# A change to a kernel

A Trainium2 kernel in raw Bass. Each change is traced through the code before it is run; then its result is given, and at the end why.

## The inputs

The reference program's inputs, by name, type and shape:

~~~text
x: float32 [3125, 256]
src: int32 [53125]
dst: int32 [53125]
L0_gnn_w: float32 [1]
L0_gnn_W1: float32 [64, 256]
L0_gnn_W2: float32 [32, 64]
L0_gnn_W3: float32 [256, 32]
L0_mix_Wq: float32 [256, 256]
L0_mix_Wkv: float32 [512, 256]
L0_mix_Wproj: float32 [256, 256]
L0_mix_bproj: float32 [256]
L0_ffn_router_w: float32 [8, 256]
L0_ffn_w1: float32 [8, 256, 256]
L0_ffn_b1: float32 [8, 256]
L0_ffn_w2: float32 [8, 256, 256]
L0_ffn_b2: float32 [8, 256]
~~~

## The kernel

This version passes the check below. Parts that the changes do not touch are left out, as marked.

~~~python
from contextlib import ExitStack
import concourse.bass as bass
import concourse.mybir as mybir
from concourse.alu_op_type import AluOpType as ALU
F32, F16, BF16 = mybir.dt.float32, mybir.dt.float16, mybir.dt.bfloat16
F32R = mybir.dt.float32r
I32, U32 = mybir.dt.int32, mybir.dt.uint32
ACT = mybir.ActivationFunctionType
AX_X = mybir.AxisListType.X
N, D = 3125, 256
NE = 53125
TP = 125
NT = N // TP
J = 5
G = NT // J
EC = NE // TP
P = 128
H1, H2 = 64, 32
NX = 8
HD = 32
NH = D // HD
EPS = 1e-5
MAGIC = 12582912.0
CB = 2 * TP
ROW = D + 6
PART, WIDE = ROW, ROW + D
TOKEN, NEXT, W_LOW, W_HIGH, MEAN, SPAN = range(D, D + 6)
W = 5
NG = N // W
NB = NG // TP
GT = TP // W
CODE = 16384
KW = 126
BLOCKS = [(0, 4), (4, 8), (8, 12), (12, 16), (16, 20), (20, 24), (24, 25)]
NBLK = len(BLOCKS)
MC = 31
ROUT = [(0, 3), (3, 8), (8, 13), (13, 17), (17, 22), (22, 25)]
NR = len(ROUT)
NOW = 17
LATE = NT - NOW
BLOCK = 4
NOW_PAIRS = [((0, 4), (8, 12)), ((4, 8), (12, 16))]
UNITS = 3 * NT
BEHIND = 3
EARLY_COUNTS = {21: (0,), 22: (1, 2), 23: (3, 4), 24: (5, 6)}
XB = 8
NCH = 2 * MC
CAP = 27 * TP
FRONT = 2 * TP
NULLS = MC - -(-N // P)
RR = NX * CAP + NULLS * P
NOWHERE = 65536.0
# ... lines 53 to 56 left out
def build(nc, a, out):
    ztab = nc.dram_tensor("ztab", (N, 3 * H1), BF16, kind="Internal").ap()
    codes = nc.dram_tensor("codes", (NE, 1), F32, kind="Internal").ap()
    xs = nc.dram_tensor("xs", (RR + (P - TP) * NT, ROW), F32, kind="Internal").ap()
    xs_next = nc.dram_tensor("xs_next", (RR, WIDE), F32, kind="Internal").ap()
    with ExitStack() as ctx:
        def sb(name, shape, dt=F32):
            return ctx.enter_context(nc.sbuf_tensor(name, shape, dt))
        def sem(name):
            return ctx.enter_context(nc.semaphore(name))
        bank = [ctx.enter_context(nc.psum_tensor(f"bank{i}", [P, 512], F32)) for i in range(8)]
        agg = bank[0:3]
        lg_ps = bank[3]
        m0, m1, h0, h1 = bank[4:8]
        y0, y1, spare = bank[0:3]
        spread_ps, mix_ps = h0, h1
        ctx_ps = (lg_ps[:, CTX0:CTX0 + D + 1], spare[:, 0:D + 1])
        setup_ps = m1
        den_ps = h0[0:TP, CB:CB + NH]
        xt_ps, hid_ps, y_ps = (y0, y1), (m0, m1), (h0, h1)
        class Region:
            def __init__(self, name, words):
                self.t, self.at, self.words = sb(name, [P, words]), 0, words
            def restart(self, at=0):
                self.at = at
                return self
            def take(self, rows, n, dt=F32):
                words = n if dt in (F32, I32) else (n + 1) // 2
                v = self.t[0:rows, self.at:self.at + words]
                self.at += words
                assert self.at <= self.words
                return v if dt == F32 else v.bitcast(dt)[:, 0:n]
# ... lines 89 to 95 left out
        HOME = LATE * P // 2
        def homes(region, at, n):
            region.restart(at)
            return [region.take(P, LATE * P, BF16).rearrange("p (t n) -> p t n", t=LATE) for _ in range(n)]
# ... lines 100 to 153 left out
        WROW = 4 * D + 2
# ... lines 155 to 201 left out
        before = sb("before", [TP, TP], BF16)
# ... lines 203 to 298 left out
        span_done, top_done, slot_known = sem("span_done"), sem("top_done"), sem("slot_known")
        sent, landed, spare_rows = sem("sent"), sem("landed"), sem("spare_rows")
        xch_in = [sem(f"xch_in{s}") for s in range(XB)]
        added = [sem(f"added{s}") for s in range(XB)]
# ... lines 303 to 305 left out
        def half_of(tile):
            return tile // (2 * BLOCK) if tile < NOW - 1 else 0 if tile < NOW else (tile - NOW) // BLOCK
        def column(tile):
            if tile < NOW - 1:
                return tile % (2 * BLOCK) * TP
            return 3 * BLOCK * TP if tile < NOW else (2 * BLOCK + (tile - NOW) % BLOCK) * TP
        def rows_of(tile):
            return half_of(tile) * H1, (half_of(tile) + 1) * H1
        def sum_out(tile, n):
            first, end = rows_of(tile)
            if tile == NOW - 1:
                return lg_ps[first:end, 0:n * TP]
            at = column(tile) % (BLOCK * TP)
            return agg[column(tile) // (BLOCK * TP)][first:end, at:at + n * TP]
        def extra_of(g):
            lo, hi = ROUT[g]
            return hi - 1 if (hi - lo) % 2 else hi
        def quad_of(tile):
            g = [lo <= tile < hi for lo, hi in ROUT].index(True)
            lo = ROUT[g][0]
            slot = sum((end - start) // 2 for start, end in ROUT[:g])
            q, at = (2, slot) if tile == extra_of(g) else ((tile - lo) % 2, slot + (tile - lo) // 2)
            return slice(q * H2, (q + 1) * H2), at
        def by_token(tile):
            g = [lo <= tile < hi for lo, hi in ROUT].index(True)
            lo = ROUT[g][0]
            if tile == extra_of(g):
                return lg_ps[0:TP, D:2 * D]
            j = tile - lo
            return (y0, y1)[j % 2][0:TP, j // 2 * D:(j // 2 + 1) * D]
        def copies_to(g):
            return sum(3 if hi - lo == J else 2 for lo, hi in ROUT[:g])
        def turned_to(g):
            return sum(2 if hi - lo == J else 1 for lo, hi in ROUT[:g])
        def pos_from(lo, hi):
            return h1[0:TP, lo * 2 * NX:hi * 2 * NX]
        def h2_at(lo, hi, step=1):
            return h2T.rearrange("p (s n) -> p s n", n=TP)[:, lo:hi:step, :]
        def ps_at(ps, lo, hi, step=1):
            return ps[:, 0:4 * TP].rearrange("p (s n) -> p s n", n=TP)[:, lo:hi:step, :]
        def count_bank(n):
            return m1 if n < NBLK else (m0, m1)[(n - NBLK) % 2]
        block = ctx.enter_context(nc.Block())
        @block.sync
        def _(sp):
            def load_x(g):
                tiles = a["x"].rearrange("(g t p) d -> g p t d", p=TP, g=G)[g]
                sp.dma_start(xb[0:112, g * J:(g + 1) * J, :], tiles[0:112]).then_inc(x_in[g], 16)
                sp.dma_start(xb[112:TP, g * J:(g + 1) * J, :], tiles[112:TP]).then_inc(x_in[g], 16)
# ... lines 355 to 416 left out
            def load_chunk(c):
                at = sp.value_load(row_of[0:1, c:c + 1], min_val=0, max_val=RR - P)
                if c >= XB:
                    sp.wait_ge(added[c % XB], c // XB * 16)
                if c < MC:
                    sp.dma_start(xch[:, c % XB, 0:ROW], xs[bass.ds(at, P), :]).then_inc(xch_in[c % XB], 16)
                else:
                    sp.wait_ge(landed, sp.value_load(need_of[0:1, c - MC:c - MC + 1], min_val=1, max_val=MC))
                    sp.dma_start(xch[:, c % XB, :], xs_next[bass.ds(at, P), :]).then_inc(xch_in[c % XB], 16)
            sp.wait_ge(table_done, 1)
            sp.wait_ge(nulls_stored, (2 + 2 * NX) * 16)
            sp.wait_ge(sent, NT * 16)
            for c in range(NCH):
                load_chunk(c)
# ... lines 431 to 433 left out
        def _(pool):
# ... lines 435 to 490 left out
            def keep(t):
                pool.wait_ge(xn_done, t + 1)
                nc.gpsimd.tensor_scalar(xb[:, t, :], xb[:, t, :], rstd1[:, t:t + 1], shift[:, t:t + 1], ALU.mult,
                                        ALU.add).then_inc(xn_added, 1)
# ... lines 495 to 566 left out
            def send(t):
                nc.gpsimd.indirect_dma_start(xs, bass.IndirectOffsetOnAxis(slot_i[:, t, 0:1], 0),
                                             rows[:, t, :], None).then_inc(sent, 16)
            pool.wait_ge(spare_rows, 16)
            for g, (lo, hi) in enumerate(ROUT):
# ... lines 572 to 576 left out
            def hand_on(c):
                pool.wait_ge(ys_done, c + 1)
                nc.gpsimd.indirect_dma_start(xs_next, bass.IndirectOffsetOnAxis(to_row[:, c:c + 1], 0),
                                             xch[:, c % XB, :], None, bounds_check=RR - 1, oob_is_err=False
                                             ).then_inc(added[c % XB], 16)
            def write_rows(c):
                pool.wait_ge(ys_done, c + 1)
                nc.gpsimd.indirect_dma_start(out, bass.IndirectOffsetOnAxis(to_row[:, c:c + 1], 0),
                                             xch[:, c % XB, PART:WIDE], None, bounds_check=N - 1, oob_is_err=False
                                             ).then_inc(added[c % XB], 16)
            def pass_on(c):
                pool.wait_ge(added[c % XB], (c // XB + 1) * 16)
                pool.sem_inc(landed, 1)
# ... lines 590 to 598 left out
        def _(act):
# ... lines 600 to 606 left out
            def copy_transposed(t):
                act.wait_ge(t1_ready, t + 1)
                if t >= 2:
                    act.wait_ge(q_ready, t - 1)
                nc.scalar.copy(xnT[:, t % 2, :, :], m0[:, 0:CB].rearrange("p (k n) -> p k n", k=2)
                               ).then_inc(t1_copied, 1)
            def read_projections(t):
# ... lines 614 to 656 left out
            act.wait_ge(g2_ready, 1)
            nc.scalar.activation(h2_at(0, 3)[0:64], ps_at(m0, 0, 3)[0:64], ACT.Relu)
            nc.scalar.activation(h2_at(0, 2)[64:96], ps_at(m0, 0, 2)[64:96], ACT.Relu).then_inc(h2_act, 1)
            def late_first():
                act.wait_ge(agg_ready, 2)
                nc.scalar.activation(h1T[:, 2 * BLOCK * TP:3 * BLOCK * TP], agg[2][:, 0:BLOCK * TP], ACT.Relu
                                     ).then_inc(h1_done, 1)
            def late_second():
                act.wait_ge(g2_ready, 4)
                nc.scalar.activation(h2_at(7, 10)[0:64], ps_at(spare, 0, 3)[0:64], ACT.Relu)
                nc.scalar.activation(h2_at(7, 10, 2)[64:96], ps_at(spare, 0, 3, 2)[64:96], ACT.Relu).then_inc(h2_act, 1)
            def token_scale(g):
                lo, hi = ROUT[g]
# ... lines 670 to 677 left out
            def normalize_tokens(g):
                lo, hi = ROUT[g]
                act.wait_ge(shift2_done, g + 1)
                for j in range(hi - lo):
                    nc.scalar.activation(xb[:, lo + j, :], x2[:, g % 3, j, :], ACT.Identity,
                                         scale=rstd2[:, g % 2, j:j + 1], bias=shift2[:, g % 2, j:j + 1]).then_inc(tk_done, 1)
            def copy_tokens(g):
# ... lines 685 to 689 left out
                if g == 0:
                    act.wait_ge(late_in[0], (NT + 1) // 2 * 16)
                    act.wait_ge(late_in[1], NT // 2 * 16)
                for k, ps in enumerate((m0, m1)):
                    nc.scalar.copy(tkT[:, g % 2, k, 0:wide], ps[:, 0:wide]).then_inc(tkT_done, 1)
                if n == J:
# ... lines 696 to 713 left out
            def copy_x(c):
                act.wait_ge(xt_ready, c + 1)
                if c >= 2:
                    act.wait_ge(hid_ready, c - 1)
                nc.scalar.copy(xT[:, c % 2, :], xt_ps[c % 2][:, 0:D]).then_inc(xT_done, 1)
            def gelu(c):
                act.wait_ge(hid_ready, c + 1)
                act.wait_ge(w_copied, c + 1)
                if c >= 2:
                    act.wait_ge(y_ready, c - 1)
                for f in range(2):
                    last = nc.scalar.activation(hT[:, c % 2, f * P:(f + 1) * P], hid_ps[c % 2][:, f * P:(f + 1) * P],
                                                ACT.Gelu, bias=wc[:, c % 3, 4 * D + f:4 * D + f + 1])
                last.then_inc(gelu_done, 1)
            def restore(c):
                s = c % XB
                nc.scalar.activation(turn[:, c:c + 1], xch[:, s, W_LOW:W_LOW + 1], ACT.Tanh).then_inc(restored, 1)
                nc.scalar.activation(xch[:, s, PART:WIDE], xch[:, s, 0:D], ACT.Identity,
                                     scale=xch[:, s, SPAN:SPAN + 1], bias=xch[:, s, MEAN:MEAN + 1]).then_inc(restored, 1)
# ... lines 733 to 742 left out
        def _(dve):
            step = [0]
            def link(ins):
                step[0] += 1
                ins.then_inc(dve_step, 1)
                dve.wait_ge(dve_step, step[0])
            def moments(t0, t1, first):
                for t in range(t0, t1):
                    if t % J == 0:
                        dve.wait_ge(x_in[t // J], 32)
                    last = nc.vector.bn_stats(stats[:, t, :], xb[:, t, :])
                link(last)
                for t in range(first, t1):
                    last = nc.vector.bn_aggr(mv[:, t, :], stats[:, t, :])
                return last
            def shifts(t0, t1, n):
                dve.wait_ge(std_done, n)
                link(nc.vector.reciprocal(rstd[:, t0:t1], std[:, t0:t1]))
                nc.vector.tensor_scalar(rstd1[:, t0:t1], rstd[:, t0:t1], 1.0, None, ALU.add)
                nc.vector.scalar_tensor_tensor(shift[:, t0:t1], mv[:, t0:t1, 0], -1.0, rstd[:, t0:t1], ALU.mult,
                                               ALU.mult).then_inc(shift_done, 1)
                dve.wait_ge(shift_done, n)
            def normalize(t):
                if t >= 4:
                    dve.wait_ge(ctx_used, t - 3)
                nc.vector.tensor_scalar(xn[:, t % 4, 0:D], xb[:, t, :], rstd[:, t:t + 1], shift[:, t:t + 1],
                                        ALU.mult, ALU.add).then_inc(xn_done, 1)
            def queries(t):
                s = t % 2
                dve.wait_ge(q_read, t + 1)
                nc.vector.scalar_tensor_tensor(qp_all[:, t, :], eq[:, s, :], 1.0, rq[:, s, :], ALU.min, ALU.add
                                               ).then_inc(qp_done, 1)
            def keys_of(t):
                s = t % 2
                dve.wait_ge(k_read, t + 1)
                nc.vector.scalar_tensor_tensor(kb[:, s, :], ek[:, s, :], 1.0, rk[:, s, :], ALU.min, ALU.add
                                               ).then_inc(k_done, 1)
            def split_sources():
                dve.wait_ge(edges_in, 32)
                nc.vector.tensor_scalar(rnd, dst[:], 1.0 / W, 0.5 / W - 0.5, ALU.mult, ALU.add)
                link(nc.vector.tensor_scalar(local[:], src, 1.0 / TP, 0.5 / TP - 0.5, ALU.mult, ALU.add))
                nc.vector.tensor_scalar(gid, rnd, MAGIC, -MAGIC, ALU.add, ALU.add)
                link(nc.vector.tensor_scalar(tile_of[:], local[:], MAGIC, -MAGIC, ALU.add, ALU.add))
            def start_codes():
                link(nc.vector.scalar_tensor_tensor(code, dst[:], float(P), src, ALU.mult, ALU.add))
                nc.vector.scalar_tensor_tensor(local[:], tile_of[:], -float(TP), src, ALU.mult, ALU.add)
                link(nc.vector.scalar_tensor_tensor(code, gid, float(CODE - P * W), code, ALU.mult, ALU.add))
            def finish_codes():
                nc.vector.scalar_tensor_tensor(code, tile_of[:], float(W * P - TP), code, ALU.mult, ALU.add
                                               ).then_inc(codes_done, 1)
                dve.wait_ge(pool_set, 1)
                nc.vector.tensor_scalar(diag, ident[0:TP, 0:TP], gid[:, 0:1], None, ALU.mult).then_inc(diag_done, 1)
# ... lines 795 to 804 left out
            def compare_rows(second):
                for b in range(NB)[3:] if second else range(3):
                    dve.wait_ge(rows_in[b], 16)
                    last = nc.vector.tensor_scalar(below[:, b, :], dst_rows[:, b, :], group_dst[:, b:b + 1], None,
                                                   ALU.is_lt)
                return last
            def find_starts():
                dve.wait_ge(below_done, 1)
                link(nc.vector.tensor_reduce(ahead[:], below, AX_X, ALU.add))
                link(nc.vector.scalar_tensor_tensor(start_f[:], row_f[:], float(EC), ahead[:], ALU.mult, ALU.add))
                nc.vector.tensor_scalar(start_i[:], start_f[:], float(NE - P), None, ALU.min).then_inc(start_done, 1)
# ... lines 816 to 853 left out
            def columns(v, t, n):
                return v[:, t * GT:(t + 1) * GT, :].rearrange("p c (a u) -> p c a u", a=1).to_broadcast(
                    [P, GT, n // 2, 2])
            def counting(n):
                return iota16[:, 0:n].rearrange("p (a m u) -> p a m u", a=1, u=2).to_broadcast([P, GT, n // 2, 2])
            def key_onehots(t):
                if t >= 2:
                    dve.wait_ge(chunk_ready, NBLK * (t - 1))
                nc.vector.tensor_tensor(koh[:, t % 2, :, :].rearrange("p c (m u) -> p c m u", u=2), counting(KW),
                                        columns(keys, t, KW), ALU.is_equal).then_inc(koh_done, 1)
            def local_onehots(t):
                if t >= 2:
                    dve.wait_ge(chunk_ready, NBLK * (t - 1))
                nc.vector.tensor_tensor(loh[:, t % 2, :, :].rearrange("p c (m u) -> p c m u", u=2), counting(P),
                                        columns(locs, t, P), ALU.is_equal).then_inc(loh_done, 1)
# ... lines 869 to 901 left out
                        last.then_inc(below_done, 1)
                if t == 11:
                    find_starts()
                if t in (15, 16):
                    read_windows(t == 16)
                if t in (17, 18):
                    make_keys(t == 18)
                if t == 19:
                    key_onehots(0)
                if t == 20:
                    local_onehots(0)
                if t == 21:
                    key_onehots(1)
                if t == 22:
                    local_onehots(1)
            def invert(t):
                if t == 0:
                    dve.wait_ge(den_ready, 1)
                else:
                    dve.wait_ge(den_spread, t)
                if t >= 2:
                    dve.wait_ge(widened, t - 1)
                heads = slice(t % 2 * NH, (t % 2 + 1) * NH)
                link(nc.vector.tensor_scalar(den[:, 0, heads], den_ps, 1e-6, None, ALU.max))
                nc.vector.reciprocal(den[:, 1, heads], den[:, 0, heads]).then_inc(den_inv, 1)
            dve.wait_ge(ctx_ready, 1)
            nc.vector.memset(ksum_of[:], 0.0)
            for c in range(2):
                last = nc.vector.tensor_copy(ksum[:, c:c + 1], ctx_ps[c][:, D:D + 1])
            link(last)
            for c in range(2):
                last = nc.vector.tensor_copy(keyed[:, c, :], ctx_ps[c][:, 0:D])
            last.then_inc(ctx_copied, 1)
            for c in range(2):
                heads = slice(c * NH // 2, (c + 1) * NH // 2)
                last = nc.vector.tensor_scalar(ksum_of[:, c, heads],
                                               same_head[:].rearrange("p (h a) -> p h a", a=HD)[:, :, 0],
                                               ksum[:, c:c + 1], None, ALU.mult)
            last.then_inc(ksum_done, 1)
            key_onehots(2)
            dve.wait_ge(ctx_turned, 1)
            nc.vector.tensor_copy(mout[:].rearrange("p c d -> p (c d)"), mix_ps[:]).then_inc(ctx_back, 1)
            invert(0)
            local_onehots(2)
            dve.wait_ge(heads_ready, 1)
            for c in range(2):
                last = nc.vector.tensor_tensor(mctx[:, c, :], mix_ps[:, c * P:(c + 1) * P], same_head[:], ALU.mult)
            last.then_inc(heads_masked, 1)
            def divide(t):
                dve.wait_ge(den_spread, t + 1)
                if t >= 2:
                    dve.wait_ge(mix_ready, t - 1)
                nc.vector.tensor_tensor(qn[:, t % 2, :], spread_ps[:, 0:CB], qp_all[:, t, :],
                                        ALU.mult).then_inc(qn_done, 1)
            def mix_add(t):
                dve.wait_ge(mix_ready, t + 1)
                dve.wait_ge(bp_added, t + 1)
                nc.vector.tensor_tensor(xb[:, t, :], xb[:, t, :], mix_ps[0:TP, 0:D], ALU.add
                                        ).then_inc(mix_added, 1)
            for t in range(NT):
                if 1 <= t < NT - 2:
                    key_onehots(t + 2)
                    local_onehots(t + 2)
                divide(t)
                if t + 1 < NT:
                    invert(t + 1)
                if t >= 1:
                    mix_add(t - 1)
            with dve.If(dve.value_load(spill[0:1, 0:1], min_val=0, max_val=1) > 0):
                dve.wait_ge(summed, NT)
                with dve.Fori(0, EC) as c:
                    dve.wait_ge(spill_landed, c * 16 + 16)
                    dve.sem_inc(passed, 1)
                    nc.vector.tensor_scalar(spill_l, iota16[0:TP, 0:TP], local[:, bass.ds(c, 1)], None, ALU.is_equal)
                    nc.vector.tensor_scalar(spill_t, iota16[0:TP, 0:NT], tile_of[:, bass.ds(c, 1)], None,
                                            ALU.is_equal).then_inc(spill_step, 1)
                    dve.wait_ge(spill_step, c + 1)
                    nc.vector.tensor_tensor(
                        spill_rhs.rearrange("p (t l) -> p t l", t=NT),
                        spill_l.rearrange("p (a l) -> p a l", a=1).to_broadcast([TP, NT, TP]),
                        spill_t.rearrange("p (t a) -> p t a", a=1).to_broadcast([TP, NT, TP]), ALU.mult
                    ).then_inc(spill_ready, 1)
                dve.wait_ge(spill_summed, EC)
            def relu(to, got):
                return nc.vector.tensor_scalar(to, got, 0.0, None, ALU.max)
            dve.wait_ge(agg_ready, 1)
            relu(h1T[:, BLOCK * TP:2 * BLOCK * TP], agg[1][:, 0:BLOCK * TP])
            relu(h1T[0:H1, 3 * BLOCK * TP:3 * BLOCK * TP + TP], lg_ps[0:H1, 0:TP]).then_inc(h1_dve, 1)
            mix_add(NT - 1)
            dve.wait_ge(g2_ready, 2)
            relu(h2_at(3, 6)[0:64], ps_at(m1, 0, 3)[0:64])
            relu(h2_at(3, 4)[64:96], ps_at(m1, 0, 1)[64:96])
            relu(h2_at(6, 7)[0:32], ps_at(m1, 3, 4)[0:32])
            relu(h2_at(6, 7)[32:64], ps_at(h0, 0, 1)[32:64]).then_inc(h2_dve, 1)
            def chain(ins):
                link(ins)
            def add_graph(g):
                lo, hi = ROUT[g]
                if g >= 3:
                    dve.wait_ge(tk_done, ROUT[g - 3][1])
                dve.wait_ge(g3_ready, hi)
                known = lo
                order = []
                for j in range(2):
                    end = min(j + 4, extra_of(g) - lo)
                    mine = list(range(lo + j, lo + end, 2))
                    got = (y0, y1)[j][0:TP, 0:len(mine) * D].rearrange("p (j d) -> p j d", d=D)
                    nc.vector.scalar_tensor_tensor(x2[:, g % 3, j:end:2, :], got, 0.0, xb[:, lo + j:lo + end:2, :],
                                                   ALU.max, ALU.add).then_inc(x2_done, len(mine))
                    known += len(mine)
                    order += [(t, known) for t in mine]
                if extra_of(g) < hi:
                    t = extra_of(g)
                    nc.vector.scalar_tensor_tensor(x2[:, g % 3, t - lo, :], by_token(t), 0.0, xb[:, t, :], ALU.max,
                                                   ALU.add).then_inc(x2_done, 1)
                    order.append((t, hi))
                for t, known in order:
                    dve.wait_ge(x2_done, known)
                    nc.vector.bn_stats(stats2[:, g % 2, t - lo, :], x2[:, g % 3, t - lo, :]).then_inc(stats2_done, 1)
                dve.wait_ge(stats2_done, hi)
                for j in range(hi - lo):
                    last = nc.vector.bn_aggr(rows[0:TP, lo + j, MEAN:SPAN + 1], stats2[:, g % 2, j, :])
                last.then_inc(var2_done, 1)
            def scale(g):
                lo, hi = ROUT[g]
                n = hi - lo
                dve.wait_ge(std2_done, g + 1)
                if g >= 2:
                    dve.wait_ge(tk_done, ROUT[g - 2][1])
                chain(nc.vector.reciprocal(rstd2[:, g % 2, 0:n], std2[:, g % 2, 0:n]))
                nc.vector.scalar_tensor_tensor(shift2[:, g % 2, 0:n], rows[0:TP, lo:hi, MEAN], -1.0, rstd2[:, g % 2, 0:n],
                                               ALU.mult, ALU.mult).then_inc(shift2_done, 1)
            def choose(g):
                lo, hi = ROUT[g]
                n = hi - lo
                dve.wait_ge(lg_ready, g + 1)
                nc.vector.tensor_copy(lg[:, 0:n, :].rearrange("p j x -> p (j x)"), lg_ps[0:TP, 0:n * NX]
                                      ).then_inc(lg_read, 1)
                dve.wait_ge(lg_read, g + 1)
                for j in range(n):
                    last = nc.vector.max(top[:, j, :], lg[:, j, :])
                chain(last)
                for j in range(n):
                    last = nc.vector.max_index(top_at[:, j, :], top[:, j, :], lg[:, j, :])
                last.then_inc(top_done, 1)
                nc.vector.tensor_tensor(gap[:, 0:n], top[:, 0:n, 0], top[:, 0:n, 1], ALU.subtract)
                dve.wait_ge(top_done, g + 1)
                for r2, pick in enumerate((ALU.min, ALU.max)):
                    nc.vector.tensor_tensor(role[:, 0:n, r2], top_at[:, 0:n, 0], top_at[:, 0:n, 1], pick)
                chain(nc.vector.tensor_tensor(first[:, 0:n], top_at[:, 0:n, 0], top_at[:, 0:n, 1], ALU.is_lt))
                for r2 in range(2):
                    last = nc.vector.tensor_tensor(oh[:, lo:hi, r2, :], iota_x[:, 0:n, :],
                                                   role[:, 0:n, r2:r2 + 1].to_broadcast([TP, n, NX]), ALU.is_equal)
                last.then_inc(oh_done, 1)
                nc.vector.scalar_tensor_tensor(rows[0:TP, lo:hi, W_LOW], first[:, 0:n], -0.5, gap[:, 0:n], ALU.add, ALU.mult)
            def weigh(g):
                lo, hi = ROUT[g]
                n = hi - lo
                dve.wait_ge(pos_ready, g + 1)
                nc.vector.tensor_tensor(place[:, 0:n, :], pos_from(lo, hi).rearrange("p (j n) -> p j n", n=2 * NX),
                                        oh[:, lo:hi].rearrange("p j r x -> p j (r x)"), ALU.mult).then_inc(pos_read, 1)
                dve.wait_ge(pos_read, g + 1)
                nc.vector.tensor_reduce(slot_f[:, 0:n], place[:, 0:n, 0:NX], AX_X, ALU.add).then_inc(slot_known, 1)
                nc.vector.tensor_reduce(rows[0:TP, lo:hi, NEXT], place[:, 0:n, NX:2 * NX], AX_X, ALU.add)
                dve.wait_ge(slot_known, g + 1)
                nc.vector.tensor_copy(slot_i[0:TP, lo:hi, 0], slot_f[:, 0:n]).then_inc(slot_done, 1)
            dve.wait_ge(rows_set, 6)
            nc.vector.tensor_scalar(cum[:], base[:], 1.0 / TP, None, ALU.mult).then_inc(cum_done, 1)
            add_graph(0)
            scale(0)
            add_graph(1)
            for g in range(NR):
                if g + 1 < NR:
                    scale(g + 1)
                choose(g)
                if g + 2 < NR:
                    add_graph(g + 2)
                weigh(g)
            nc.vector.tensor_scalar(up_to[:], e_diff[:], 0.0, None, ALU.is_ge)
            dve.wait_ge(pos_ready, NR)
            counts = pos_from(NT, NT + 1)[0:1, :].rearrange("p (r x) -> p r x", r=2)
            nc.vector.tensor_copy(list_row[:, :, 0:NX], counts)
            chain(nc.vector.tensor_tensor(held_of[:], counts, base[0:1, :].rearrange("p (r x) -> p r x", r=2),
                                          ALU.subtract))
            chain(nc.vector.tensor_scalar(nch[:], held_of[:], 1.0 / P, (P - 1.0) / P - 0.5 + 0.25 / P, ALU.mult, ALU.add))
            chain(nc.vector.tensor_scalar(nch[:], nch[:], MAGIC, -MAGIC, ALU.add, ALU.add))
            for r2 in range(2):
                last = nc.vector.tensor_tensor(upto[:, r2, :, :], up_to[:], nch[:, r2:r2 + 1, :].to_broadcast([1, NX, NX]),
                                               ALU.mult)
            chain(last)
            chain(nc.vector.tensor_reduce(ends[:], upto[:], AX_X, ALU.add))
            for r2 in range(2):
                last = nc.vector.tensor_tensor(past[:, r2, :, :], ends[:, r2:r2 + 1, :].to_broadcast([1, MC, NX]),
                                               chunk_of[:].rearrange("p (c a) -> p c a", a=1).to_broadcast([1, MC, NX]),
                                               ALU.is_le)
            chain(last)
            nc.vector.tensor_tensor(passed_by, past[:, 1, :, :], ends[:, 0:1, :].to_broadcast([1, MC, NX]), ALU.mult)
            chain(nc.vector.tensor_reduce(expert_f[:], past[:], AX_X, ALU.add))
            chain(nc.vector.tensor_reduce(need[:], passed_by, AX_X, ALU.max))
            nc.vector.tensor_scalar(need_of[:], need[:], 1.0, None, ALU.max)
            chain(nc.vector.scalar_tensor_tensor(list_row[:, :, 0:NX], ends[:], -float(P), list_row[:, :, 0:NX],
                                                 ALU.mult, ALU.add))
            chain(nc.vector.tensor_tensor(to_next[:], list_row[:, :, 1:NX + 1], list_row[:, :, 0:NX], ALU.subtract))
            for r2 in range(2):
                last = nc.vector.tensor_tensor(past[:, r2, :, :], past[:, r2, :, :],
                                               to_next[:, r2:r2 + 1, :].to_broadcast([1, MC, NX]), ALU.mult)
            chain(last)
            chain(nc.vector.tensor_reduce(prior[:], past[:], AX_X, ALU.add))
            for r2 in range(2):
                last = nc.vector.scalar_tensor_tensor(first_row[:, r2, :], prior[:, r2, :], list_row[:, r2, 0:1],
                                                      chunk_row[:], ALU.add, ALU.add)
            chain(last)
            nc.vector.tensor_copy(row_of[:], first_row[:].rearrange("p r c -> p (r c)"))
            nc.vector.tensor_scalar(expert_i[:], expert_f[:].rearrange("p r c -> p (r c)"), NX - 1.0, None, ALU.min
                                    ).then_inc(table_done, 1)
            dve.wait_ge(table_done, 1)
            dve.wait_ge(w_in, 80)
            dve.wait_ge(b2_done, 48)
            def copy_weights(c):
                e = dve.value_load(expert_i[0:1, c:c + 1], min_val=0, max_val=NX - 1)
                if c >= 3:
                    dve.wait_ge(y_ready, c - 2)
                nc.vector.tensor_copy(wc[:, c % 3, :].rearrange("p (a f) -> p a f", a=1), w_all[:, bass.ds(e, 1), :])
                nc.vector.tensor_copy(b2c[:, c % 3, :].rearrange("p (a f) -> p a f", a=1), b2all[:, bass.ds(e, 1), :]
                                      ).then_inc(w_copied, 1)
            def weigh_rows(c):
                s = c % XB
                goal, weight = (NEXT, W_LOW) if c < MC else (TOKEN, W_HIGH)
                if c < MC:
                    dve.wait_ge(restored, 2 * c + 2)
                    nc.vector.scalar_tensor_tensor(xch[:, s, W_LOW:W_HIGH + 1], halves[:], turn[:, c:c + 1], half[:],
                                                   ALU.mult, ALU.add)
                link(nc.vector.tensor_copy(to_row[:, c:c + 1], xch[:, s, goal:goal + 1]))
                dve.wait_ge(y_ready, c + 1)
                nc.vector.scalar_tensor_tensor(xch[:, s, PART:WIDE], y_ps[c % 2][:, 0:D], xch[:, s, weight:weight + 1],
                                               xch[:, s, PART:WIDE], ALU.mult, ALU.add).then_inc(ys_done, 1)
            copy_weights(0)
            copy_weights(1)
            for c in range(NCH):
                if c + 2 < NCH:
                    copy_weights(c + 2)
                dve.wait_ge(xch_in[c % XB], (c // XB + 1) * 16)
                weigh_rows(c)
        @block.tensor
        def _(pe):
            def zero(ps, start):
                w = ps.shape[-1]
                return nc.tensor.matmul(ps, zeros[:, 0:ps.shape[0]], zeros[:, 0:w], start=start, stop=not start,
                                        skip_group_check=True)
            def keep_clock(ps, n):
                for _ in range(n):
                    nc.tensor.matmul(ps[:], ones16[:], zeros[:], start=True, stop=True)
            pe.wait_ge(pool_set, 1)
            def transpose(t):
                pe.wait_ge(xn_done, t + 1)
                if t >= 1:
                    pe.wait_ge(t1_copied, t)
                for k in range(2):
                    last = nc.tensor.transpose(m0[:, k * TP:(k + 1) * TP],
                                               xn[:, t % 4, k * P:(k + 1) * P], ident[0:TP, 0:TP])
                last.then_inc(t1_ready, 1)
            def project(t):
                s = t % 2
                pe.wait_ge(t1_copied, t + 1)
                if t == 0:
                    pe.wait_ge(z_in, 16)
                if t == 0:
                    pe.wait_ge(kv_in, 16)
                if t >= 2:
                    pe.wait_ge(z_copied, t - 1)
                    pe.wait_ge(k_read, t - 1)
                for k in range(2):
                    last = nc.tensor.matmul((y0, y1)[s][0:TP, 0:H1 + D], xnT[:, s, k, :], wzkv[:, k, 0:H1 + D],
                                            start=(k == 0), stop=(k == 1))
                last.then_inc(zk_ready, 1)
                if t == 0:
                    pe.wait_ge(q_in, 16)
                if t >= 2:
                    pe.wait_ge(q_read, t - 1)
                for c in range(2):
                    for k in range(2):
                        last = nc.tensor.matmul((h0, h1)[s][:, c * TP:(c + 1) * TP], wq[:, k, c * P:(c + 1) * P],
                                                xnT[:, s, k, :], start=(k == 0), stop=(k == 1))
                last.then_inc(q_ready, 1)
            def context(t):
                pe.wait_ge(k_done, t + 1)
                for c in range(2):
                    last = nc.tensor.matmul(ctx_ps[c], kb[:, t % 2, c * P:(c + 1) * P], xn[:, t % 4, :], start=False,
                                            stop=False, skip_group_check=True)
                last.then_inc(ctx_used, 1)
            def count_chunks(n):
                t, i = divmod(n, NBLK)
                lo, hi = BLOCKS[i]
                if i == 0:
                    pe.wait_ge(koh_done, t + 1)
                    pe.wait_ge(loh_done, t + 1)
                if n == 0:
                    pe.wait_ge(keys_done, 2)
                elif n < NBLK:
                    pe.wait_ge(adj_done, n)
                elif n > NBLK:
                    pe.wait_ge(adj_done, n - 1)
                for c in range(lo, hi):
                    last = nc.tensor.matmul(count_bank(n)[:, (c - lo) * TP:(c - lo + 1) * TP], loh[:, t % 2, c, :],
                                            koh[:, t % 2, c, 0:TP], start=True, stop=True)
                last.then_inc(chunk_ready, 1)
            zero(lg_ps[:, 0:CTX0 + D + 1], True)
            zero(ctx_ps[1], True)
            transpose(0)
            for t in range(NT):
                if t + 1 < NT:
                    transpose(t + 1)
                project(t)
                early = EARLY_COUNTS.get(t, ())
                if len(early) == 2:
                    count_chunks(early[0])
                if t >= 1:
                    context(t - 1)
                if early:
                    count_chunks(early[-1])
                if t == 5:
                    pe.wait_ge(diag_done, 1)
                    nc.tensor.matmul(setup_ps[0:TP, 0:TP], ones[:, 0:TP], diag, start=True, stop=True
                                     ).then_inc(first_ready, 1)
                if t == 16:
                    pe.wait_ge(row_done, 1)
                    pe.wait_ge(value_done, 1)
                    for b in range(4):
                        last = nc.tensor.transpose(setup_ps[:, b * TP:(b + 1) * TP], value[:, b, :], ident[0:TP, 0:TP])
                    last.then_inc(turned, 1)
                if t == 17:
                    pe.wait_ge(held_done, 1)
                    nc.tensor.matmul(setup_ps[:, 504:505], ones[:], held[:], start=True, stop=True
                                     ).then_inc(held_ready, 1)
                if t == 18:
                    pe.wait_ge(keys_done, 1)
                    nc.tensor.transpose(setup_ps[:, 0:TP], value[:, 4, :], ident[0:TP, 0:TP]).then_inc(turned, 1)
            context(NT - 1)
            zero(ctx_ps[0], False)
            zero(ctx_ps[1], False).then_inc(ctx_ready, 1)
            def add_up(t, i):
                if i == 0:
                    pe.wait_ge(turned_in[t % 2], (t // 2 + 1) * 16)
                if t == 0 and i == 0:
                    pe.wait_ge(zparts_done, G)
                    pe.wait_ge(wident_done, 1)
                for part in range(3):
                    for lo, hi in (NOW_PAIRS[i] if i < 2 else [(NOW - 1, NOW)]):
                        nc.tensor.matmul(sum_out(lo, hi - lo), zparts[:, t, part, :], adjT[0:TP, t % 2, lo:hi, 0:TP],
                                         start=False, stop=False, skip_group_check=True)
                if i == 2:
                    nc.tensor.matmul(sum_out(t, 1), z[:, t, :], wident[:], start=False, stop=False,
                                     skip_group_check=True).then_inc(summed, 1)
            def add_later(first, end):
                for t, part in (divmod(u, 3) for u in range(first, end)):
                    if part == 0:
                        pe.wait_ge(late_in[t % 2], (t // 2 + 1) * 16)
                    for lo in (0, BLOCK):
                        nc.tensor.matmul(sum_out(NOW + lo, BLOCK), zparts[:, t, part, :],
                                         later[t][0:TP, lo:lo + BLOCK, 0:TP], start=False, stop=False,
                                         skip_group_check=True)
            def denominators(t):
                for c in range(2):
                    last = nc.tensor.matmul(den_ps[:, 0:NH], qp_all[:, t, c * TP:(c + 1) * TP], ksum_of[:, c, :],
                                            start=(c == 0), stop=(c == 1))
                return last
# ... lines 1268 to 1277 left out
            def attend(t):
                pe.wait_ge(qn_done, t + 1)
                if t >= 1:
                    pe.wait_ge(mix_added, t)
                for c in range(2):
                    last = nc.tensor.matmul(mix_ps[0:TP, 0:D], qn[:, t % 2, c * TP:(c + 1) * TP], mout[:, c, :],
                                            start=(c == 0), stop=(c == 1))
                last.then_inc(mix_ready, 1)
            pe.wait_ge(k_read, NT)
            pe.wait_ge(z_copied, NT)
            for ps in agg[0:2]:
                zero(ps[:], True)
            pe.wait_ge(q_read, NT)
            for i in range(NBLK):
                count_chunks(NBLK + i)
                if i == 2:
                    pe.wait_ge(ctx_copied, 1)
                    for c in range(2):
                        for k in range(2):
                            at = (2 * c + k) * P
                            last = nc.tensor.transpose(mix_ps[:, at:at + P], keyed[:, c, k * P:(k + 1) * P], ident[:])
                    last.then_inc(ctx_turned, 1)
                    zero(agg[2][:], True)
                if i == 4:
                    pe.wait_ge(ksum_done, 1)
                    denominators(0).then_inc(den_ready, 1)
            pe.wait_ge(ctx_back, 1)
            for c in range(2):
                for k in range(2):
                    e = H1 + D + c * P
                    last = nc.tensor.matmul(mix_ps[:, c * P:(c + 1) * P], wzkv[:, k, e:e + P],
                                            mout[:, c, k * P:(k + 1) * P], start=(k == 0), stop=(k == 1))
            last.then_inc(heads_ready, 1)
            spread(0)
            for t in range(1, NT):
                for i in range(NBLK):
                    if t + 1 < NT:
                        count_chunks(NBLK * (t + 1) + i)
                    if t == 1 and i == 2:
                        pe.wait_ge(mix_in, 32)
                        pe.wait_ge(heads_masked, 1)
                        for c in range(2):
                            last = nc.tensor.matmul(mix_ps[:, c * D:(c + 1) * D], mctx[:, c, :], wp[:, c, :],
                                                    start=True, stop=True)
                        last.then_inc(mout_ready, 1)
                    if i == (4 if t == 1 else 0):
                        spread(t)
                    if 2 <= i < 5:
                        add_up(t - 1, i - 2)
                    if t == 1 and i == 6:
                        pe.wait_ge(mout_done, 1)
                    if i == 6:
                        attend(t - 1)
            add_later(0, 12)
            for i in range(3):
                add_up(NT - 1, i)
            with pe.If(pe.value_load(spill[0:1, 0:1], min_val=0, max_val=1) > 0):
                with pe.Fori(0, EC) as c:
                    pe.wait_ge(spill_ready, c + 1)
                    for part in range(3):
                        for lo, hi in (*NOW_PAIRS[0], *NOW_PAIRS[1], (NOW - 1, NOW), (NOW, NOW + BLOCK), (NOW + BLOCK, NT)):
                            last = nc.tensor.matmul(sum_out(lo, hi - lo), spill_rows[:, part, :],
                                                    spill_rhs[:, lo * TP:hi * TP], start=False, stop=False,
                                                    skip_group_check=True)
                    last.then_inc(spill_summed, 1)
            for ps in agg[0:2]:
                zero(ps[:, 0:BLOCK * TP], False)
            zero(lg_ps[:, 0:TP], False).then_inc(agg_ready, 1)
            attend(NT - 1)
            add_later(12, 15)
            pe.wait_ge(adj_done, NBLK * NT)
            def graph2(ps, tiles, first):
                for t in tiles:
                    half, end = rows_of(t)
                    q, at = quad_of(t)
                    last = nc.tensor.matmul(ps[q, (at - first) * TP:(at - first + 1) * TP], w2g[half:end, :],
                                            h1T[half:end, column(t):column(t) + TP], start=True, stop=True)
                return last
            pe.wait_ge(h1_done, 1)
            pe.wait_ge(h1_dve, 1)
            graph2(m0, range(0, 8), 0).then_inc(g2_ready, 1)
            graph2(h0, range(16, 17), 6)
            graph2(m1, range(8, 16), 3).then_inc(g2_ready, 1)
            add_later(15, 18)
            def graph2_late():
                pe.wait_ge(h1_done, 2)
                graph2(spare, range(NOW, NOW + BLOCK), 7).then_inc(g2_ready, 1)
                pe.wait_ge(g2_ready, 3)
                graph2(spare, range(NOW + BLOCK, NT), 7).then_inc(g2_ready, 1)
            def graph3(g):
                lo, hi = ROUT[g]
                if g < 2:
                    pe.wait_ge(h2_act, 1)
                elif g < 4:
                    pe.wait_ge(h2_dve, 1)
                else:
                    pe.wait_ge(h2_act, 2)
                if g >= 1:
                    pe.wait_ge(x2_done, lo)
                for t in range(lo, hi):
                    if t == extra_of(g) and g >= 2:
                        pe.wait_ge(lg_read, g - 1)
                    q, at = quad_of(t)
                    nc.tensor.matmul(by_token(t), h2T[q, at * TP:(at + 1) * TP], w3g[q, :],
                                     start=True, stop=True).then_inc(g3_ready, 1)
            def transpose_tokens(g, units):
                lo, hi = ROUT[g]
                if g == 0:
                    pe.wait_ge(h2_act, 1)
                    pe.wait_ge(h2_dve, 1)
                else:
                    pe.wait_ge(tkT_done, copies_to(g))
                for j in range(hi - lo):
                    pe.wait_ge(tk_done, lo + j + 1)
                    for k in range(2):
                        ps = (m0, m1)[k][:, j * TP:(j + 1) * TP] if j < 4 else h0[:, k * TP:(k + 1) * TP]
                        last = nc.tensor.transpose(ps, xb[:, lo + j, k * P:(k + 1) * P], ident[0:TP, 0:TP])
                    if j in (3, hi - lo - 1):
                        last.then_inc(t3_ready, 1)
                    elif units:
                        add_later(units + j, units + j + 1)
                    else:
                        nc.tensor.matmul(h0[:, P * 2:P * 4], ones16[:], zeros[:, 0:P * 2], start=True, stop=True)
            def logits(g):
                pe.wait_ge(tkT_done, copies_to(g + 1))
                if g == 0:
                    pe.wait_ge(ffn_in, 16)
                else:
                    pe.wait_ge(lg_read, g)
                if g + 1 < NR:
                    pe.wait_ge(x2_done, ROUT[g + 1][1])
                for j in range(ROUT[g][1] - ROUT[g][0]):
                    for k in range(2):
                        last = nc.tensor.matmul(lg_ps[0:TP, j * NX:(j + 1) * NX], tkT[:, g % 2, k, j * TP:(j + 1) * TP],
                                                rw[:, k, :], start=(k == 0), stop=(k == 1))
                last.then_inc(lg_ready, 1)
            def positions(g):
                lo, hi = ROUT[g]
                n = 2 * NX
                pe.wait_ge(oh_done, g + 1)
                if g >= 1:
                    pe.wait_ge(pos_read, g)
                for t in range(lo, hi):
                    later = oh[:, t, :, :].rearrange("p (a r) x -> p a (r x)", a=1).to_broadcast([TP, NT - t, n])
                    nc.tensor.matmul(pos_from(t + 1, NT + 1).rearrange("p (j n) -> p j n", n=n),
                                     ones16[0:TP, 0:TP], later, start=False, stop=(t == NT - 1), skip_group_check=True)
                nc.tensor.matmul(pos_from(lo, hi), before[:], oh[:, lo:hi].rearrange("p j r x -> p (j r x)"),
                                 start=False, stop=True, skip_group_check=True).then_inc(pos_ready, 1)
            graph3(0)
            add_later(18, 24)
            graph3(1)
            add_later(24, 33)
            transpose_tokens(0, 0)
            pe.wait_ge(cum_done, 1)
            pe.wait_ge(mix_added, NT)
            nc.tensor.matmul(pos_from(0, NT + 1).rearrange("p (j n) -> p j n", n=2 * NX), ones16[0:TP, 0:TP],
                             cum[:].rearrange("p (a n) -> p a n", a=1).to_broadcast([TP, NT + 1, 2 * NX]),
                             start=True, stop=False, skip_group_check=True)
            add_later(33, 39)
            logits(0)
            graph3(2)
            add_later(39, 45)
            transpose_tokens(1, 45)
            positions(0)
            add_later(48, 57)
            logits(1)
            graph3(3)
            add_later(57, 63)
            transpose_tokens(2, 63)
            positions(1)
            add_later(66, UNITS)
            zero(spare[:, 0:BLOCK * TP], False).then_inc(agg_ready, 1)
            logits(2)
            graph2_late()
            for g in range(2, NR):
                if g + 1 < NR:
                    transpose_tokens(g + 1, 0)
                if g + 2 < NR:
                    graph3(g + 2)
                positions(g)
                if g + 1 < NR:
                    keep_clock(spare, 3)
                    logits(g + 1)
            def turn_rows(c):
                pe.wait_ge(xch_in[c % XB], (c // XB + 1) * 16)
                if c >= 2:
                    pe.wait_ge(xT_done, c - 1)
                for k in range(2):
                    last = nc.tensor.transpose(xt_ps[c % 2][:, k * P:(k + 1) * P], xch[:, c % XB, k * P:(k + 1) * P],
                                               ident[:])
                last.then_inc(xt_ready, 1)
            def first_layer(c):
                pe.wait_ge(xT_done, c + 1)
                pe.wait_ge(w_copied, c + 1)
                if c >= 2:
                    pe.wait_ge(gelu_done, c - 1)
                for f in range(2):
                    for k in range(2):
                        last = nc.tensor.matmul(hid_ps[c % 2][:, f * P:(f + 1) * P],
                                                wc[:, c % 3, k * D + f * P:k * D + (f + 1) * P],
                                                xT[:, c % 2, k * P:(k + 1) * P], start=(k == 0), stop=(k == 1))
                last.then_inc(hid_ready, 1)
            def second_layer(c):
                pe.wait_ge(gelu_done, c + 1)
                if c >= 2:
                    pe.wait_ge(ys_done, c - 1)
                nc.tensor.matmul(y_ps[c % 2][:, 0:D], ones16[:], b2c[:, c % 3, :], start=True, stop=False)
                for f in range(2):
                    last = nc.tensor.matmul(y_ps[c % 2][:, 0:D], hT[:, c % 2, f * P:(f + 1) * P],
                                            wc[:, c % 3, (2 + f) * D:(3 + f) * D], start=False, stop=(f == 1))
                last.then_inc(y_ready, 1)
            pe.wait_ge(tkT_done, copies_to(NR))
            keep_clock(m0, 22)
            pe.wait_ge(pos_read, NR)
            pe.wait_ge(x2_done, NT)
            pe.wait_ge(table_done, 1)
            keep_clock(m0, 8)
            turn_rows(0)
            turn_rows(1)
            first_layer(0)
            for c in range(NCH):
                if c + 2 < NCH:
                    turn_rows(c + 2)
                if c + 1 < NCH:
                    first_layer(c + 1)
                second_layer(c)
def kernel(**inputs):
    import numpy as np
    import concourse.bacc as bacc
    from concourse.bass_utils import run_bass_kernel_spmd
    g = {k: np.asarray(v) for k, v in inputs.items()}
    arrays = {
        "x": g["x"], "src": g["src"], "dst": g["dst"], "w": g["L0_gnn_w"],
        "W1T": g["L0_gnn_W1"].T, "W2T": g["L0_gnn_W2"].T, "W3T": g["L0_gnn_W3"].T,
        "WqT": g["L0_mix_Wq"].T, "WkvT": g["L0_mix_Wkv"].T, "WpT": g["L0_mix_Wproj"].T,
        "bp": g["L0_mix_bproj"], "rT": g["L0_ffn_router_w"].T,
        "w1": g["L0_ffn_w1"], "w2": g["L0_ffn_w2"], "b2": g["L0_ffn_b2"],
        "b1T": g["L0_ffn_b1"].reshape(NX * 2, P).T,
    }
    arrays = {k: np.ascontiguousarray(v) for k, v in arrays.items()}
    nc = bacc.Bacc("TRN2", target_bir_lowering=False, num_devices=1)
    a = {k: nc.dram_tensor(f"in_{k}", v.shape, mybir.dt.from_np(v.dtype), kind="ExternalInput").ap()
         for k, v in arrays.items()}
    out = nc.dram_tensor("out", (N, D), F32, kind="ExternalOutput").ap()
    build(nc, a, out)
    r = run_bass_kernel_spmd(nc, [{f"in_{k}": v for k, v in arrays.items()}], core_ids=[0])
    return r.results[0]["out"]
~~~

## The check

Each version is built for the chip and then run in the instruction-level simulator with its race detector on. The run must end, and the outputs must be finite and agree with the reference within bounds. A version can fail by a data race, a semaphore race, a deadlock, NaN or inf, wrong values, a read of memory that it has not written, or a refusal by the build. The simulator fills memory that was never written with NaN and refuses most reads of bytes that still belong to an earlier tile.

## Change 1, to the kernel above

~~~diff
--- before.py
+++ after.py
@@ -1074,9 +1074,12 @@
                 if g + 1 < NR:
                     scale(g + 1)
                 choose(g)
+                if g >= 2:
+                    weigh(g)
                 if g + 2 < NR:
                     add_graph(g + 2)
-                weigh(g)
+                if g < 2:
+                    weigh(g)
             nc.vector.tensor_scalar(up_to[:], e_diff[:], 0.0, None, ALU.is_ge)
             dve.wait_ge(pos_ready, NR)
             counts = pos_from(NT, NT + 1)[0:1, :].rearrange("p (r x) -> p r x", r=2)
@@ -1452,12 +1455,13 @@
             for g in range(2, NR):
                 if g + 1 < NR:
                     transpose_tokens(g + 1, 0)
+                positions(g)
                 if g + 2 < NR:
                     graph3(g + 2)
-                positions(g)
                 if g + 1 < NR:
                     keep_clock(spare, 3)
                     logits(g + 1)
+                    keep_clock(spare, 8)
             def turn_rows(c):
                 pe.wait_ge(xch_in[c % XB], (c // XB + 1) * 16)
                 if c >= 2:
@@ -1487,11 +1491,13 @@
                                             wc[:, c % 3, (2 + f) * D:(3 + f) * D], start=False, stop=(f == 1))
                 last.then_inc(y_ready, 1)
             pe.wait_ge(tkT_done, copies_to(NR))
-            keep_clock(m0, 22)
+            keep_clock(m0, 30)
             pe.wait_ge(pos_read, NR)
             pe.wait_ge(x2_done, NT)
             pe.wait_ge(table_done, 1)
-            keep_clock(m0, 8)
+            keep_clock(m0, 12)
+            pe.wait_ge(sent, NT * 16)
+            keep_clock(m0, 14)
             turn_rows(0)
             turn_rows(1)
             first_layer(0)
~~~

### Trace

1. Hunks in order.
 - Vector routing loop: for `g >= 2`, `weigh(g)` moves ahead of `add_graph(g + 2)`. Touches `place`, `slot_f`, `slot_i`, `rows`, `x2`, `stats2`, bank h1, `pos_ready`, `pos_read`, `g3_ready`, `x2_done`.
 - PE loop: `positions(g)` moves ahead of `graph3(g + 2)` (h1; y0, y1, `lg_ps`), and `keep_clock(spare, 8)` is added after `logits(g + 1)` (bank 2).
 - PE tail: 22 becomes 30 and 8 becomes 12 on m0; a new wait `sent >= 400`; 14 more on m0.

2. Does the pair of moves make a cycle? At g=2 Vector runs `scale(3)`, `choose(2)`, `weigh(2)`, `add_graph(4)`. PE runs `transpose_tokens(3)`, `positions(2)`, `graph3(4)`, `logits(3)`.
 - `weigh(2)` needs `pos_ready` 3, from `positions(2)`. That needs `oh_done` 3 from `choose(2)`, already behind Vector, and `pos_read` 2 from `weigh(1)`.
 - `choose(2)` needs `lg_ready` 3, from `logits(2)` before the PE loop.
 - `transpose_tokens(3)` needs `tk_done` up to 17, which follows `scale(3)`.
 - `graph3(4)` needs `x2_done` 17 (`add_graph(3)`, iteration 1), `h2_act` 2 and `lg_read` 3.
 - `add_graph(4)` needs `g3_ready` 22 and `tk_done` 8, and `logits(3)` needs `x2_done` 22. Both sit after the moved calls.
 Every edge points backward. At g=3 the calls are `graph3(5)` and `add_graph(5)`, with the same shape; at g=4 and 5 there is neither, so order is as before.

3. Could the Activation queue, whose group loop is left out, close a cycle through `var2_done`? `add_graph(4)` now also waits behind `weigh(2)`. In the old code `add_graph(4)` already waited on `graph3(4)`, issued after `transpose_tokens(3)`. So Activation work that `transpose_tokens(3)` needs could never sit behind `add_graph(4)`. The one new dependency, `positions(2)`, waits only on Vector semaphores. The hidden order cannot bring a cycle in.

4. Does Vector overwrite something early? From `weigh(1)` to `weigh(2)` now come `scale(3)` and `choose(2)`. `place` is rewritten after `choose(2)` and the wait on `pos_ready`; its earlier readers are on the same in-order queue, and the waits `slot_known` and `dve_step` lie between. `add_graph(4)` writes `x2` slot 1, last used by group 1, covered by `tk_done` 8; `stats2` slot 0 was read by Vector itself, and `dve_step` waits lie between. In `rows`, `weigh` writes NEXT and `add_graph` writes MEAN and SPAN of other tiles. `link` counts in emission order, and the moved calls do not use it.

5. Is `slot_done` now too early for Pool's `send`, which reads all of `rows[:, t, :]`? The Pool lines between are left out. Vector writes MEAN and SPAN of group g in `add_graph(g)`, before `choose(g)`; W_LOW is written at the end of `choose(g)`, NEXT ahead of the slot copy. What `add_graph(g + 2)` waited for concerns later groups, apart from `tk_done` for g-1, which `logits(g)` through `tkT_done` already implies. Groups 4 and 5 always had no `add_graph` before `weigh`.

6. Can the moved PE writes meet a PSUM reader? `positions(g)` writes h1 after `pos_read` g, so `weigh(g-1)` has read it. `graph3(4)` writes the extra tile in `lg_ps` only after `lg_read` 3; y0 and y1 are guarded by `x2_done` 17. `logits(3)` waits `lg_read` 3 and `x2_done` 22, which covers Vector's read of that extra tile. Order against h1 does not matter there, since the banks differ.

7. Is `spare` free for the added eight? Activation's last printed reads of it are `late_second`, ending in `h2_act` 2. `graph3(4)` waits for 2 before the first use at g=2. Vector's `add_graph` reads y0, y1 and `lg_ps`, never bank 2. At g=5 the block is skipped. Later `xt_ps` is banks 0 and 1.

8. Is m0 free in the tail? `tkT_done >= copies_to(NR)` precedes the first thirty and covers Activation's copies. `first_layer(0)` writes m0 later from the same queue. The operands `ones16` and `zeros` are already used this way.

9. Can `sent >= 400` hang PE or be met ambiguously? The printed increment is 25 sends at 16, exactly 400, so only all of them meet it. SP waits for the same value before loading any chunk, and `turn_rows(0)` needs `xch_in` from that load. The last send needs `slot_done` from `weigh(5)`, whose PE part, `positions(5)`, is already issued. No new cycle.

10. The riskiest access is `add_graph(4)` reading y0/y1 after a blocking `weigh(2)`; `dve.wait_ge(g3_ready, hi)` closes it, with `graph3(4)` reachable after `positions(2)`. Both queues were moved consistently, and nothing found fails. The forecast is a pass, with some doubt left for the unseen Pool and Activation lines.

Verdict before the run: it passes the check (chance of passing: 92 in 100).

### Result

The version passed the check. It also gave the right result on a Trainium2 chip.

## Why change 1 passed

A near version failed with a semaphore race:

~~~text
SemaphoreRace: PE (I-9087) waits for semaphore $225 sent >= 304, which can be met by Pool (I-1827) (incremented it to 16), Pool (I-1830) (incremented it to 32), Pool (I-1833) (incremented it to 48), Pool (I-1839) (incremented it to 64), Pool (I-1842) (incremented it to 80), Pool (I-1845) (incremented it to 96), Pool (I-1848) (incremented it to 112), Pool (I-1851) (incremented it to 128), Pool (I-1857) (incremented it to 144), Pool (I-1860) (incremented it to 160), Pool (I-1863) (incremented it to 176), Pool (I-1866) (incremented it to 192), Pool (I-1869) (incremented it to 208), Pool (I-1875) (incremented it to 224), Pool (I-1878) (incremented it to 240), Pool (I-1881) (incremented it to 256 [cut]
~~~

From that version to this one:

~~~diff
--- before.py
+++ after.py
@@ -1492,11 +1492,10 @@
                 last.then_inc(y_ready, 1)
             pe.wait_ge(tkT_done, copies_to(NR))
-            keep_clock(m0, 12)
-            for left in range(6, -1, -1):
-                pe.wait_ge(sent, (NT - left) * 16)
-                keep_clock(m0, 5)
+            keep_clock(m0, 30)
             pe.wait_ge(pos_read, NR)
             pe.wait_ge(x2_done, NT)
             pe.wait_ge(table_done, 1)
+            keep_clock(m0, 12)
+            pe.wait_ge(sent, NT * 16)
             keep_clock(m0, 14)
             turn_rows(0)
~~~

The new line most easily got wrong is `pe.wait_ge(sent, NT * 16)`. Each `send` is an indirect DMA from Pool that adds 16 to the one semaphore `sent`, and several can be in flight. With 25 sends, `NT * 16` is 400, the whole sum: it cannot be reached until every send has given all 16, whatever order they finish in. SP already waits for the same 400.

The near version looped `for left in range(6, -1, -1)` over `pe.wait_ge(sent, (NT - left) * 16)`. Its first target is 19 * 16 = 304, the number in the message. Six later sends can add to the same semaphore, so 304 does not say that a particular 19 have landed. The message lists Pool increments that can meet that wait; it is cut after 256. This version drops the partial targets 304 to 384 and keeps only 400.

The Trainium skill's DMA page gives the chip's side: a DMA's 16 engines finish independently, so with two DMAs on one semaphore a wait for a partial sum can pass before the earlier has landed. The race itself is the checker's report. The near version on a chip: not run.

The reordering holds because the waits of the moved calls point backward: `positions(g)` waits only for `oh_done` and `pos_read`, which `choose(g)` and `weigh(g - 1)` give, and `weigh(g)` waits on PE only for `pos_ready` from `positions(g)`.

The trace in hindsight. The forecast was right. Step 9 decided the point on which the near version failed: 25 sends at 16 make exactly 400, "so only all of them meet it". Steps 2 and 3 decided the reordering. Step 10 named `add_graph(4)` as the riskiest access, while the near run shows that the target of the `sent` wait was the closer edge. Step 3 reasoned around Activation's left-out group loop, step 5 around left-out Pool lines, and step 9's claim that the last send needs `slot_done` from `weigh(5)` rests on Pool lines not printed. The pass settles the doubt about unseen Pool and Activation lines for the simulator, and the correct chip run agrees.

To carry over. When a change adds a wait on a semaphore that many in-flight DMAs share, check whether the target is the full sum of all their increments; a partial multiple of 16 does not say which of them have landed, unless each increment it leaves out is ordered after the wait or after the increments it counts.
